# A change to a kernel

A Trainium2 kernel in raw Bass. Each change is traced through the code before it is run; then its result is given, and at the end why.

## The inputs

The reference program's inputs, by name, type and shape:

~~~text
L0_attn_x: float32 [2, 1024, 128]
L0_attn_Wq: float32 [16, 8, 8]
L0_attn_Wk: float32 [16, 8, 8]
L0_attn_Wv: float32 [16, 8, 8]
L0_attn_W_O: float32 [128, 128]
L0_ffn_Wqkv: float32 [6, 128, 3072]
L0_ffn_q_scale: float32 [6, 64]
L0_ffn_k_scale: float32 [6, 64]
L0_ffn_Wo: float32 [6, 1024, 128]
L0_ffn_ln_g: float32 [6, 128]
L0_ffn_ln_b: float32 [6, 128]
L0_ffn_W1: float32 [6, 128, 682]
L0_ffn_b1: float32 [6, 682]
L0_ffn_W2: float32 [6, 341, 128]
L0_ffn_b2: float32 [6, 128]
~~~

## The kernel

This version passes the check below. Parts that the changes do not touch are left out, as marked.

~~~python
from contextlib import ExitStack
import numpy as np
import concourse.bass as bass
from concourse import mybir
F32 = mybir.dt.float32
BF16 = mybir.dt.bfloat16
I32 = mybir.dt.int32
ALU = mybir.AluOpType
ACT = mybir.ActivationFunctionType
AX_X = mybir.AxisListType.X
P = 128
BANK = 512
PAIR = 2 * BANK
# ... lines 14 to 17 left out
A_HEADS = 16
A_DIM = 8
A_SLOT = 32
A_PER_GROUP = P // A_SLOT
A_GROUPS = A_HEADS // A_PER_GROUP
HEADS = 16
HEAD_DIM = 64
HALF = HEAD_DIM // 2
WINDOW = 32
SIM_SCALE = 8.0
INNER = HEADS * HEAD_DIM
CHUNKS = INNER // P
WPT = P // WINDOW
GROUP = 4
def rotary_constants(n):
# ... lines 33 to 41 left out
    tab_c = np.zeros((n, 2, HEAD_DIM), f)
    tab_s = np.zeros((n, 2, HEAD_DIM), f)
# ... lines 44 to 48 left out
def mask_constants():
    i = np.arange(P)
    ident = np.eye(P, dtype=np.float32)
# ... lines 52 to 62 left out
    def wait_ge(self, sem, value):
        if value > self.passed.get(sem.name, 0):
            self.passed[sem.name] = value
            self.engine.wait_ge(sem, value)
class Count:
    def __init__(self):
        self.n = 0
    def up(self, by=1):
        self.n += by
# ... lines 72 to 80 stand in the diff
    x, consts = ins["x"], ins["consts"]
    batches, seq, dim = x.shape
    layers = ins["Wqkv"].shape[0]
    tiles = seq // P
    all_tiles = batches * tiles
    ff = ins["W2"].shape[1]
    ff_rows = [min(P, ff - P * c) for c in range((ff + P - 1) // P)]
    nf = len(ff_rows)
    assert dim == P and ins["Wqkv"].shape[2] == 3 * INNER
# ... lines 90 to 92 left out
    with ExitStack() as ctx:
        def sb(name, shape, dt=F32):
            return ctx.enter_context(nc.sbuf_tensor(name, shape, dt))
        S = {name: ctx.enter_context(nc.semaphore(name)) for name in SEMAPHORES}
        banks = ctx.enter_context(nc.psum_tensor("banks", [P, 4, PAIR], F32))
        ARENA = 37 * PAIR + 8
        arena = sb("arena", [P, ARENA])
        used_words = {"A": 0, "F": 0}
        def carve(owner, words):
            at = used_words[owner]
            used_words[owner] = at + words
            assert used_words[owner] <= ARENA
            return arena[:, at:at + words]
        ident = sb("ident", [P, P])[:, :]
        MASKS = 3 * P + 4 * WINDOW
        cst_b = sb("cst_b", [P, MASKS], BF16)
        ident_b = cst_b[:, 0:P]
        mask_rows, mask_cols = cst_b[:, P:2 * P], cst_b[:, 2 * P:3 * P]
        win_b = sb("win_b", [P, 2, 8, 2 * WINDOW], BF16)
        base_c, base_s = sb("base_c", [P, tiles, 2, HEAD_DIM]), sb("base_s", [P, tiles, 2, HEAD_DIM])
        X = sb("X", [P, all_tiles, P])
# ... lines 114 to 124 left out
        qk_gain = sb("qk_gain", [P, 2, HEAD_DIM])
        tab_cl, tab_sl = sb("tab_cl", [P, tiles, 2, HEAD_DIM]), sb("tab_sl", [P, tiles, 2, HEAD_DIM])
        ss, rn = sb("ss", [P, 2 * HEADS]), sb("rn", [P, 2 * HEADS])
        mx_t, sm_t, rs_o = sb("mx_t", [P, HEADS]), sb("sm_t", [P, HEADS]), sb("rs_o", [P, HEADS])
# ... lines 129 to 155 stand in the diff
        ya = carve("A", seq).rearrange("p (t d) -> p t d", d=P)
        cat = carve("A", all_tiles * P).rearrange("p (t d) -> p t d", d=P)
        def stack(*shape):
            flat = carve("F", int(np.prod(shape)))
            names = " ".join("abc"[:len(shape)])
            return flat.rearrange(f"p ({names}) -> p {names}", **dict(zip("abc", shape))) if len(shape) > 1 else flat
        PTs = [stack(2 * HEADS, P).rearrange("p (s h) q -> p s h q", s=2) for _ in range(2)]
        xfT = [stack(seq + 1) for b in range(batches)]
        PB, QT = stack(HEADS, 2 * WINDOW), stack(CHUNKS, P)
        xsT = [stack(seq + 1) for b in range(batches)]
# ... lines 166 to 177 left out
        stack_in = [ctx.enter_context(nc.semaphore(f"stack{i}")) for i in range(RING)]
        rows_in = [ctx.enter_context(nc.semaphore(f"rows{i}")) for i in range(RING)]
        def of_tile(n):
# ... lines 181 to 192 stand in the diff
            return sum(1 for n in range(i, tile_count, 3) if n % tiles)
        last_on, pair_of, before = {}, {}, {}
        turns = Count()
        def place(use, n_pairs, *readers):
            i = turns.n % n_pairs
# ... lines 198 to 233 stand in the diff
        for s in range(steps):
            if s < n_tiles and s % GROUP == 0:
                place(("xsT", s // GROUP), 4, "xs_ready", 2 * (s // GROUP) + 2)
            if 0 <= s - 7 < n_tiles:
                place(("wo", s - 7), 4, "x_attn", s - 7 + 1)
            if 0 <= s - 6 < n_tiles:
                place(("pv", s - 6), 4, "ot", s - 6 + 1)
# ... lines 241 to 264 left out
        def tensor_program(e):
            w = Once(e)
            def pair(*use):
                if before[use]:
                    w.wait_ge(S[before[use][0]], before[use][1])
                return banks[:, pair_of[use], :]
            def a_project(b):
                ps = pair("a_xT", b)
                w.wait_ge(S["ident_in"], 16)
                w.wait_ge(S["x_norm"], (b + 1) * tiles)
                for t in range(tiles):
                    last = e.transpose(ps[:, P * t:P * (t + 1)], X[:, b * tiles + t, :], ident)
                last.then_inc(S["a_xT"], 1)
                for m in range(2):
                    ps = pair("a_proj", b, m)
                    w.wait_ge(S["a_xnT"], b + 1)
                    w.wait_ge(S["wdiag"], 3)
                    for c in range(seq // BANK):
                        last = e.matmul(ps[:, BANK * c:BANK * (c + 1)], w_diag[m], xnT[:, BANK * c:BANK * (c + 1)],
# ... lines 284 to 342 stand in the diff
                w.wait_ge(S["a_acc"], g + 1)
                for t in range(tiles):
                    last = e.transpose(ps[:, P * t:P * (t + 1)], accT[:, P * t:P * (t + 1)], ident)
                last.then_inc(S["a_accT"], 1)
            def a_output(b):
                ps = pair("a_out", b)
                w.wait_ge(S["a_cat"], (b + 1) * A_GROUPS)
                w.wait_ge(S["wout_in"], 16)
                for t in range(tiles):
                    last = e.matmul(ps[:, P * t:P * (t + 1)], cat[:, b * tiles + t, :], w_out_a, start=True, stop=True)
# ... lines 353 to 380 stand in the diff
                if l:
                    w.wait_ge(S["x_ff"], G - batches * halves + 1)
                for k in range(GROUP):
                    last = e.transpose(ps[:, P * k:P * (k + 1)], X[:, b * tiles + half * GROUP + k, :], ident)
                last.then_inc(S["xsT"], 1)
            def project(n):
                l, b, t = of_tile(n)
                for m in range(2):
                    ps = pair("proj", n, m)
                    w.wait_ge(S["qk_in"], 16 * (l + 1))
                    w.wait_ge(S["xs_ready"], 2 * (n // GROUP) + 2)
                    for c in range(2):
                        at = m * INNER + BANK * c
# ... lines 394 to 403 left out
            def score(n):
# ... lines 405 to 424 left out
                for c in range(2):
                    at = 2 * INNER + BANK * c
# ... lines 427 to 462 left out
            def ff_back(G):
# ... lines 464 to 466 left out
                for k in range(GROUP):
                    at = (half * GROUP + k) * P
# ... lines 469 to 476 left out
            def ff_up(G):
                l, b, half = of_group(G)
                for c, n in enumerate(ff_rows):
                    ps = pair("f3", G, c)
                    w.wait_ge(S["xft"], G + 1)
                    for m in range(2):
                        at = m * ff + P * c
# ... lines 484 to 513 left out
        def vector_program(e):
            w = Once(e)
            ln_step, ss_step, mx_step, soft_step, f_step = Count(), Count(), Count(), Count(), Count()
# ... lines 517 to 545 left out
            def a_split(b, m):
                w.wait_ge(S["a_hi"], 2 * b + m + 1)
                w.wait_ge(S["a_lo"], 2 * b + m)
                e.tensor_tensor(rest, banks[:, pair_of["a_proj", b, m], :], parts[:, 0, :], ALU.subtract).then_inc(S["a_rest"], 1)
# ... lines 550 to 570 stand in the diff
                w.wait_ge(S["a_accT"], g + 1)
                w.wait_ge(S["a_cat"], g)
                e.reciprocal(a_sum, psv[:, :, :, A_DIM]).then_inc(S["a_recip"], 1)
                w.wait_ge(S["a_recip"], g + 1)
                e.tensor_tensor(
                    cat[:, b * tiles:(b + 1) * tiles, :].rearrange("p t (g j d) -> p t g j d", j=A_PER_GROUP, d=A_DIM)[:, :, g % A_GROUPS],
                    psv[:, :, :, 0:A_DIM], a_sum.unsqueeze(3).to_broadcast([P, tiles, A_PER_GROUP, A_DIM]),
                    ALU.mult).then_inc(S["a_cat"], 1)
            def a_output(b):
                w.wait_ge(S["a_out"], b + 1)
                w.wait_ge(S["xa_in"], 16 * (b + 1))
                if b:
                    w.wait_ge(S["ya_out"], 16 * b)
                e.tensor_tensor(ya.rearrange("p t d -> p (t d)"), banks[:, pair_of["a_out", b], :],
                                xa.rearrange("p t d -> p (t d)"), ALU.add).then_inc(S["a_y"], 1)
            for b in range(batches):
# ... lines 587 to 594 left out
                e.tensor_scalar(ln_v[:, 0:tiles], mean_var[:, 0:tiles, 1], EPS, None, ALU.add).then_inc(S["ln_step"], ln_step.up())
                ln_rsqrt(tiles, S["ln_step"], ln_step)
                for i in range(tiles):
                    e.tensor_scalar(xb[:, i, :], xb[:, i, :], mean_var[:, i, 0:1], ln_r[:, i:i + 1], ALU.subtract,
                                    ALU.mult).then_inc(S["x_norm"], 1)
                w.wait_ge(S["x_norm"], (b + 1) * tiles)
                if b == 0:
                    w.wait_ge(S["masks_in"], 16)
                    e.tensor_copy(cst_b[:, :], cst[:, 0:MASKS]).then_inc(S["masks_b"], 1)
                    w.wait_ge(S["masks_b"], 1)
                    for m in range(2):
                        at = 3 * P + 2 * WINDOW * m
                        e.tensor_copy(win_b[:, m, :, :], cst_b[:, at:at + 2 * WINDOW].unsqueeze(1).to_broadcast([P, 8, 2 * WINDOW])
                                      ).then_inc(S["masks_b"], 1)
                    for m in range(2):
# ... lines 610 to 630 stand in the diff
            def norms(n):
                w.wait_ge(S["sq"], 2 * n + 2)
                w.wait_ge(S["rn"], n)
                w.wait_ge(S["rc"], 2 * n)
                e.tensor_reduce(ss[:, :], qk_sq.rearrange("p m (h d) -> p (m h) d", d=HEAD_DIM), AX_X, ALU.add).then_inc(S["ss_sum"], 1)
                w.wait_ge(S["ss_sum"], n + 1)
                e.tensor_scalar(ss[:, :], ss[:, :], NORM_FLOOR ** 2, None, ALU.max).then_inc(S["ss_step"], ss_step.up())
                w.wait_ge(S["ss_step"], ss_step.n)
                e.tensor_scalar(rs_h[:, :], ss[:, :].bitcast(I32), 1, None, ALU.logical_shift_right).then_inc(S["ss_step"], ss_step.up())
                w.wait_ge(S["ss_step"], ss_step.n)
                e.tensor_scalar(rn[:, :].bitcast(I32), rs_h[:, :], -1.0, RSQRT_MAGIC, ALU.mult, ALU.add).then_inc(S["seed"], 1)
# ... lines 642 to 645 left out
                    e.tensor_tensor(qk_rot[:, m, :], qk_rot[:, m, :], qk_sw[:, m, :], ALU.add).then_inc(S["rot"], 1)
# ... lines 647 to 665 left out
            def subtract(n):
# ... lines 667 to 674 left out
            def rotate(n):
                l, b, t = of_tile(n)
                raw = qk_raw[n % 2]
# ... lines 678 to 741 left out
            w.wait_ge(S["ya_back"], 16)
            for t0 in range(0, all_tiles, GROUP):
                g = slice(t0, t0 + GROUP)
                w.wait_ge(S["x_ff"], n_groups - (all_tiles - t0) // GROUP + 1)
                e.tensor_tensor(YA[:, g, :], X[:, g, :], YA[:, g, :], ALU.add).then_inc(S["final"], 1)
        def scalar_program(e):
            w = Once(e)
# ... lines 749 to 755 stand in the diff
                w.wait_ge(S["a_proj"], 2 * b + m + 1)
                if m or b:
                    w.wait_ge(S["parts0_out"], 16 * (b + m))
                    w.wait_ge(S["parts1_out"], 16 * b)
                e.copy(parts[:, 0, :], banks[:, pair_of["a_proj", b, m], :]).then_inc(S["a_hi"], 1)
# ... lines 761 to 816 stand in the diff
                l, b, half = of_group(G)
                c0 = half * GROUP * P
                ps = banks[:, pair_of["xsT", G], :]
                w.wait_ge(S["xsT"], G + 1)
                w.wait_ge(S["v_proj"], max(0, GROUP * (G - 2)))
                w.wait_ge(S["proj"], max(0, 2 * GROUP * (G - 2)))
                e.copy(xsT[b][0:64, c0:c0 + GROUP * P], ps[0:64, 0:GROUP * P]).then_inc(S["xs_ready"], 1)
                e.copy(xsT[b][64:P, c0 + 1:c0 + 1 + GROUP * P], ps[64:P, 0:GROUP * P]).then_inc(S["xs_ready"], 1)
            def project(n):
                raw = qk_raw[n % 2]
# ... lines 827 to 900 left out
                    turn(s - 2)
                if s < n_tiles:
                    project(s)
# ... lines 904 to 921 stand in the diff
                w.wait_ge(S["tabs_in"], 32)
                w.wait_ge(S["rc"], 2 * all_tiles * l)
                w.wait_ge(S["sw"], 4 * all_tiles * l)
                e.tensor_tensor(tab_cl[:, :, :, :], base_c[:, :, :, :],
                                qk_gain[:, :, :].unsqueeze(1).to_broadcast([P, tiles, 2, HEAD_DIM]), ALU.mult).then_inc(S["tab_c"], 1)
                for d, o in ((0, HALF), (HALF, 0)):
# ... lines 928 to 937 stand in the diff
                w.wait_ge(S["zero_xs"], b + 1)
                e.memset(xfT[b][HEAD_DIM:P, 0:1], 0.0).then_inc(S["zero_xf"], 1)
                w.wait_ge(S["zero_xf"], b + 1)
            for i, PT in enumerate(PTs):
                e.memset(PT, 0.0).then_inc(S["zero_pt"], 1)
                w.wait_ge(S["zero_pt"], i + 1)
            def norms(n):
                y, v, t = rn[:, :], ss[:, :], rs_g[:, :]
                w.wait_ge(S["seed"], n + 1)
                for i in range(3):
                    e.tensor_tensor(t, y, y, ALU.mult).then_inc(S["newton"], newton.up())
                    w.wait_ge(S["newton"], newton.n)
                    e.tensor_tensor(t, t, v, ALU.mult).then_inc(S["newton"], newton.up())
                    w.wait_ge(S["newton"], newton.n)
                    e.tensor_scalar(t, t, -0.5, 1.5, ALU.mult, ALU.add).then_inc(S["newton"], newton.up())
# ... lines 953 to 959 left out
            def rotate(n):
                l, b, t = of_tile(n)
                raw = qk_raw[n % 2]
# ... lines 963 to 978 left out
                    e.tensor_copy(KT[n % 2][:, :, 0:WINDOW], KT[(n - 1) % 2][:, :, P:P + WINDOW]).then_inc(S["kp"], 1)
# ... lines 980 to 1001 left out
        def sync_program(e):
            w = Once(e)
            def load_layer(l):
# ... lines 1005 to 1011 left out
                for c, n in enumerate(ff_rows):
                    e.dma_start(w_2[s][0:n, c, :], ins["W2"][l, P * c:P * c + n, :]).then_inc(done, 16)
                    for m in range(2):
                        at = m * ff + P * c
# ... lines 1016 to 1021 left out
                w.wait_ge(S["proj"], 2 * all_tiles * l)
                e.dma_start(w_qkv[:, 0:2 * INNER], ins["Wqkv"][l, :, 0:2 * INNER]).then_inc(S["qk_in"], 16)
            def load_v(l):
                w.wait_ge(S["v_proj"], all_tiles * l)
                e.dma_start(w_qkv[:, 2 * INNER:3 * INNER], ins["Wqkv"][l, :, 2 * INNER:3 * INNER]).then_inc(S["v_in"], 16)
            def load_gains(l):
                w.wait_ge(S["tab_s"], 2 * l)
                w.wait_ge(S["tab_c"], l)
                for m, name in enumerate(("q_scale", "k_scale")):
                    e.dma_start(qk_gain[:, m, :], ins[name][l:l + 1, :].to_broadcast([P, HEAD_DIM])).then_inc(S[f"gain{m}_in"], 16)
            def load_stacks(g):
                b = g // A_GROUPS
                for j in range(A_PER_GROUP):
# ... lines 1035 to 1042 stand in the diff
                        rows = slice(ROWS // PARTS * s, ROWS // PARTS * (s + 1))
                        e.dma_start(QS[slot][rows, :], q[:, s:s + 1, :].to_broadcast([A_DIM, PARTS, seq])).then_inc(stack_in[slot], 16)
                    e.dma_start(KS[slot][0:ROWS, :], k.rearrange("d r n -> (d r) n").unsqueeze(0).to_broadcast([PARTS, ROWS // PARTS, seq])
                                ).then_inc(stack_in[slot], 16)
            def store_parts(b):
                for m in range(2):
# ... lines 1049 to 1059 stand in the diff
                e.dma_start(xa, x[b].rearrange("(e t) d -> e t d", t=tiles)).then_inc(S["xa_in"], 16)
                w.wait_ge(S["a_y"], b + 1)
                e.dma_start(scratch[b].rearrange("(e t) d -> e t d", t=tiles), ya).then_inc(S["ya_out"], 16)
            for b in range(batches):
                e.dma_start(X[:, b * tiles:(b + 1) * tiles, :], x[b].rearrange("(t p) d -> p t d", p=P)
                            ).then_inc(S["x_in" if b == 0 else "x_in1"], 16)
            e.dma_start(ident, consts[:, 0:P]).then_inc(S["ident_in"], 16)
            e.dma_start(cst, consts).then_inc(S["masks_in"], 16)
            for m, name in enumerate(("Wq", "Wk", "Wv")):
                e.dma_start(w_rows[m], ins[name].rearrange("h d e -> (h d) e")).then_inc(S["wa_in"], 16)
            e.dma_start(w_out_a, ins["W_O"]).then_inc(S["wout_in"], 16)
            w.wait_ge(S["ones_set"], 1)
            for slot in range(RING):
                e.dma_start(KS[slot][ROWS:ROWS + PARTS, :], ones_b[0:PARTS, :]).then_inc(S["ones_out"], 16)
            store_parts(0)
            for g in range(3):
                load_stacks(g)
            for tab, src in ((base_c, ins["tab_c"]), (base_s, ins["tab_s"])):
                e.dma_start(tab[:, :, :, :], src.rearrange("(t p) m d -> p t m d", p=P)).then_inc(S["tabs_in"], 16)
            load_layer(0)
            load_layer(1)
# ... lines 1081 to 1099 stand in the diff
                if t:
                    w.wait_ge(S["v_ready"], n)
                    e.dma_start(Vp[n % 3][0:WINDOW, :], V[(n - 1) % 3][P - WINDOW:P, :]).then_inc(vp_head_in[n % 3], 16)
                w.wait_ge(S["v_ready"], n + 1)
                e.dma_start(Vp[n % 3][WINDOW:P, :], V[n % 3][0:P - WINDOW, :]).then_inc(vp_body_in[n % 3], 16)
            w.wait_ge(S["ya_out"], 16 * batches)
# ... lines 1106 to 1118 left out
            w.wait_ge(S["ss_sum"], n_tiles)
# ... lines 1120 to 1125 left out
            w.wait_ge(S["out_done"], 16 * all_tiles // GROUP)
# ... lines 1127 to 1136 left out
def kernel(**inputs):
# ... lines 1138 to 1140 left out
    arrays = {short: np.ascontiguousarray(inputs[name]) for name, short in NAMES.items()}
    shape = arrays["x"].shape
    arrays["consts"] = mask_constants()
    arrays["tab_c"], arrays["tab_s"] = rotary_constants(shape[1])
    ins = {n: nc.dram_tensor(n, a.shape, mybir.dt.from_np(a.dtype), kind="ExternalInput").ap() for n, a in arrays.items()}
    out = nc.dram_tensor("out", shape, F32, kind="ExternalOutput").ap()
    scratch = nc.dram_tensor("scratch", shape, F32, kind="Internal").ap()
    parts_dram = nc.dram_tensor("parts_dram", [shape[0], 2, P, 3, shape[1]], BF16, kind="Internal").ap()
    build(nc, ins, out, scratch, parts_dram)
    result = run_bass_kernel_spmd(nc, [arrays], core_ids=[0])
    return result.results[0]["out"]
~~~

## The check

Each version is built for the chip and then run in the instruction-level simulator with its race detector on. The run must end, and the outputs must be finite and agree with the reference within bounds. A version can fail by a data race, a semaphore race, a deadlock, NaN or inf, wrong values, a read of memory that it has not written, or a refusal by the build. The simulator fills memory that was never written with NaN and refuses most reads of bytes that still belong to an earlier tile. The race detector takes semaphore waits and drains, with what follows from them, as order. Queue order serves between TensorE's matmuls and transposes, except in the row-tile case below; on another engine it does not order a compute instruction's write after an earlier compute instruction's read, whatever the distance. It also counts as data races, when nothing orders them, two engines on one PSUM bank and 32-partition quadrant, reads included; two matmuls from different row tiles of one tiling mode into one bank and quadrant; and two Pool instructions in which different Q7 cores both read or both write the same 16 partitions, the cores being counted from each operand's start partition. A wait on an engine's compute instruction covers its earlier compute instructions. Most reads of SBUF or PSUM bytes last written under another tensor's name are refused, padding included.

## Change 1, to the kernel above

~~~diff
--- before.py
+++ after.py
@@ -72,9 +72,9 @@
         return by
 SEMAPHORES = """x_in x_in1 ident_in masks_in wa_in wout_in tabs_in w0_in w1_in qk_in v_in gain0_in gain1_in ones_out
 parts0_out parts1_out xa_in ya_out ya_back out_done
-ln_step x_norm masks_b wdiag ones_set a_xT a_xnT a_proj a_hi a_rest a_mid a_lo a_vproj a_va a_va_ones
-a_sc a_max a_mT a_mhi a_mrest a_mmid a_mlo a_wsc a_exp a_gather a_acc a_accT a_recip a_cat a_out a_y
-tab_c tab_s w_zero zero_pt zero_xs zero_xf xsT xs_ready proj raw sq ss_sum ss_step seed newton rn qn sw rc rot tk tq kt_ready qt_ready kp
+ln_step x_norm masks_b wdiag ones_set a_xT a_xnT a_proj a_hi a_rest a_mid a_lo a_vproj a_va va_set
+a_sc a_max a_mstep a_mlo a_mT a_mrows a_wsc a_exp a_gather a_acc a_accT a_recip a_cat a_out a_y
+tab_c tab_s zero_pt zero_xs zero_xf xsT xs_ready proj raw sq ss_sum ss_step seed newton rn qn sw rc rot tk tq kt_ready qt_ready kp
 sc mx sub v_proj v_ready vp_first ex soft bt pt pv ot wo x_attn
 f_xT xf_ready f_T f_step xf_norm f_nT xft h gel u f_out x_add x_ff final""".split()
 def build(nc, ins, out, scratch, parts_dram):
@@ -129,27 +129,37 @@
         PARTS = 3
         ROWS = A_DIM * PARTS * PARTS
         RING = 3 * A_PER_GROUP
-        LEAD = tiles * A_PER_GROUP + 13
         a_groups = batches * A_GROUPS
-        per_group = tiles * A_PER_GROUP
-        items = a_groups * per_group
+        MAX_UNITS, WEIGH_UNITS = [], []
+        for t in range(tiles):
+            n = seq - P * t
+            per_unit = 1 if n > BANK else 2 if n > BANK // 2 else 4
+            for j in range(0, A_PER_GROUP, per_unit):
+                MAX_UNITS.append((tiles - 1 - t, j, per_unit))
+                WEIGH_UNITS.append((t, j, per_unit))
+        UNITS = len(WEIGH_UNITS)
+        last_unit = [max(u for u in range(UNITS) if WEIGH_UNITS[u][0] == t) for t in range(tiles)]
+        units = a_groups * UNITS
+        LEAD = UNITS + 8
+        MAXIMA_AT, TAIL, ROW_DMAS = 2, 10, PARTS
         QS = [carve("A", seq // 2).bitcast(BF16) for _ in range(RING)]
         KS = [carve("A", seq // 2).bitcast(BF16) for _ in range(RING)]
         cst = carve("A", MASKS + A_HEADS * A_DIM)
         own_head = cst[:, MASKS:].rearrange("p (h d) -> p h d", d=A_DIM)
-        w_diag = [carve("A", P) for m in range(2)]
-        w_pad = carve("A", A_HEADS * A_SLOT).rearrange("p (h d) -> p h d", d=A_SLOT)
+        w_diag = [carve("A", P) for m in range(3)]
         xnT = carve("A", seq)
         parts = carve("A", PARTS * seq // 2).bitcast(BF16).rearrange("p (s n) -> p s n", s=PARTS)
         rest = carve("A", seq)
         m_neg = [carve("A", tiles * A_PER_GROUP).rearrange("p (t j) -> p t j", j=A_PER_GROUP) for _ in range(2)]
-        m_parts = [carve("A", PARTS * seq // 2).bitcast(BF16).rearrange("p (s n) -> p s n", s=PARTS) for _ in range(2)]
-        m_rest = carve("A", seq)
+        M_ROWS = A_PER_GROUP * PARTS * tiles
+        m_parts = [carve("A", M_ROWS // 2).bitcast(BF16).rearrange("p (j s t) -> p j s t", j=A_PER_GROUP, s=PARTS) for _ in range(2)]
+        m_rows = [carve("A", P // 2).bitcast(BF16) for _ in range(2)]
+        m_rest = carve("A", tiles * A_PER_GROUP).rearrange("p (j t) -> p j t", j=A_PER_GROUP)
         ones_b = carve("A", seq // 2).bitcast(BF16)
         w_rows = [carve("A", A_DIM) for _ in range(3)]
         w_out_a = carve("A", P)
         VA = carve("A", tiles * A_HEADS * A_SLOT).rearrange("p (t h d) -> p t h d", h=A_HEADS, d=A_SLOT)
-        pt_ring = [carve("A", seq) for _ in range(4)]
+        pt_ring = [carve("A", A_PER_GROUP * seq).rearrange("p (j q) -> p j q", j=A_PER_GROUP) for _ in range(2)]
         accT = carve("A", seq)
         a_sum = carve("A", tiles * A_PER_GROUP).rearrange("p (t j) -> p t j", j=A_PER_GROUP)
         xa = carve("A", seq).rearrange("p (t d) -> p t d", d=P)
@@ -181,12 +191,12 @@
             return n // all_tiles, n // tiles % batches, n % tiles
         def of_group(G):
             return G // (batches * halves), G // halves % batches, G % halves
-        def max_item(k):
-            r = k % per_group
-            return k // per_group, tiles - 1 - r // A_PER_GROUP, r % A_PER_GROUP
-        def weigh_item(k):
-            r = k % per_group
-            return k // per_group, r // A_PER_GROUP, r % A_PER_GROUP
+        def unit_of(u, table):
+            t, j, many = table[u % UNITS]
+            return u // UNITS, t, j, many, PAIR // many
+        def quad_at(s):
+            s -= 2
+            return [(s // UNITS, t) for t in range(tiles) if s >= 0 and s < units and s % UNITS == last_unit[t]]
         def slot_of(g, j):
             return (g * A_PER_GROUP + j) % RING
         def heads_loaded(tile_count, i):
@@ -198,36 +208,33 @@
             turns.up()
             pair_of[use], before[use] = i, last_on.get(i)
             last_on[i] = readers
-        for b in range(batches):
-            if b == 0:
-                place(("a_xT", b), 3, "a_xnT", b + 1)
-                for m in range(2):
-                    place(("a_proj", b, m), 3, "a_rest", 2 * b + m + 1)
-                for t in range(tiles):
-                    place(("a_vproj", b, t), 3, "a_va", b * tiles + t + 1)
-        for s in range(-LEAD, items):
+        place(("a_xT", 0), 3, "a_xnT", 1)
+        for m in range(2):
+            place(("a_proj", 0, m), 3, "a_rest", m + 1)
+        place(("a_vproj", 0), 3, "a_va", 1)
+        for s in range(-LEAD, units + TAIL):
             k = s + LEAD
-            if k < items:
+            if k < units:
                 place(("a_sc", k), 3, "a_max", k + 1)
-                if k % per_group == per_group - 1:
-                    g = k // per_group
-                    place(("a_mT", g), 3, "a_mrest", g + 1)
-                    if g % A_GROUPS == A_GROUPS - 3 and g // A_GROUPS + 1 < batches:
-                        b = g // A_GROUPS + 1
-                        place(("a_xT", b), 3, "a_xnT", b + 1)
-                        for m in range(2):
-                            place(("a_proj", b, m), 3, "a_rest", 2 * b + m + 1)
-            if s >= 0:
+            g, at = divmod(k - MAXIMA_AT, UNITS)
+            if at == UNITS - 1 and 0 <= g < a_groups:
+                place(("a_mT", g), 3, "a_mrows", g + 1)
+                if g % A_GROUPS == A_GROUPS - 3 and g // A_GROUPS + 1 < batches:
+                    b = g // A_GROUPS + 1
+                    place(("a_xT", b), 3, "a_xnT", b + 1)
+                    for m in range(2):
+                        place(("a_proj", b, m), 3, "a_rest", 2 * b + m + 1)
+            if 0 <= s < units:
                 place(("a_wsc", s), 3, "a_exp", s + 1)
-                if s % per_group == per_group - 1:
-                    g = s // per_group
+            g, at = s // UNITS - 1, s % UNITS
+            if g >= 0:
+                b = g // A_GROUPS
+                if at == 2 and g % A_GROUPS == A_GROUPS - 1 and b + 1 < batches:
+                    place(("a_vproj", b + 1), 3, "a_va", b + 2)
+                if at == 4:
                     place(("a_accT", g), 3, "a_cat", g + 1)
-                    if g % A_GROUPS == A_GROUPS - 1:
-                        b = g // A_GROUPS
-                        place(("a_out", b), 3, "a_y", b + 1)
-                        if b + 1 < batches:
-                            for t in range(tiles):
-                                place(("a_vproj", b + 1, t), 3, "a_va", (b + 1) * tiles + t + 1)
+                if at == 8 and g % A_GROUPS == A_GROUPS - 1:
+                    place(("a_out", b), 3, "a_y", b + 1)
         last_on[3] = ("a_acc", a_groups)
         turns.n = 0
         steps = n_tiles + 7 + 5
@@ -284,59 +291,59 @@
                                         start=True, stop=True)
                     last.then_inc(S["a_proj"], 1)
             def a_project_v(b):
+                ps = pair("a_vproj", b)
+                w.wait_ge(S["a_xnT"], b + 1)
                 for t in range(tiles):
-                    ps = pair("a_vproj", b, t)
-                    w.wait_ge(S["a_xnT"], b + 1)
-                    e.matmul(ps[:, 0:BANK], xnT[:, P * t:P * (t + 1)], w_pad.rearrange("p h d -> p (h d)"),
-                             start=True, stop=True).then_inc(S["a_vproj"], 1)
+                    last = e.matmul(ps[:, P * t:P * (t + 1)], xnT[:, P * t:P * (t + 1)], w_diag[2], start=True, stop=True)
+                last.then_inc(S["a_vproj"], 1)
             def a_scores(k):
-                g, qt, j = max_item(k)
+                g, qt, j0, many, apart = unit_of(k, MAX_UNITS)
                 n = P * (qt + 1)
-                slot = slot_of(g, j)
                 ps = pair("a_sc", k)
                 w.wait_ge(S["masks_b"], 1)
-                w.wait_ge(stack_in[slot], 64 * (g // 3 + 1))
-                for c in range((n + BANK - 1) // BANK):
-                    end = min(n, BANK * (c + 1))
-                    e.matmul(ps[:, BANK * c:end], QS[slot][0:ROWS, P * qt:P * (qt + 1)], KS[slot][0:ROWS, BANK * c:end],
-                             start=True, stop=True)
-                e.matmul(ps[:, n - P:n], ident_b, mask_rows, start=False, stop=True,
-                         skip_group_check=True).then_inc(S["a_sc"], 1)
+                for i in range(many):
+                    slot, at = slot_of(g, j0 + i), apart * i
+                    w.wait_ge(stack_in[slot], 64 * (g // 3 + 1))
+                    for c in range((n + BANK - 1) // BANK):
+                        end = min(n, BANK * (c + 1))
+                        e.matmul(ps[:, at + BANK * c:at + end], QS[slot][0:ROWS, P * qt:P * (qt + 1)],
+                                 KS[slot][0:ROWS, BANK * c:end], start=True, stop=True)
+                    last = e.matmul(ps[:, at + n - P:at + n], ident_b, mask_rows, start=False, stop=True, skip_group_check=True)
+                last.then_inc(S["a_sc"], 1)
             def a_maxima_out(g):
                 ps = pair("a_mT", g)
-                w.wait_ge(S["a_max"], (g + 1) * per_group)
-                for t in range(tiles):
-                    last = e.transpose(ps[0:A_PER_GROUP, P * t:P * (t + 1)], m_neg[g % 2][:, t, :], ident)
-                last.then_inc(S["a_mT"], 1)
+                w.wait_ge(S["a_mlo"], g + 1)
+                e.matmul(ps[0:M_ROWS, 0:P], m_parts[g % 2].rearrange("p j s t -> p (j s t)"), ident_b,
+                         start=True, stop=True).then_inc(S["a_mT"], 1)
             def a_weigh(s):
-                g, kt, j = weigh_item(s)
-                q0 = P * kt
-                slot = slot_of(g, j)
+                g, kt, j0, many, apart = unit_of(s, WEIGH_UNITS)
+                q0, n = P * kt, seq - P * kt
                 ps = pair("a_wsc", s)
-                w.wait_ge(rows_in[slot], 48 * (g // 3 + 1))
                 w.wait_ge(S["ones_out"], 16 * RING)
+                for i in range(many):
+                    slot, at = slot_of(g, j0 + i), apart * i
+                    w.wait_ge(rows_in[slot], 16 * ROW_DMAS * (g // 3 + 1))
+                    for c in range((n + BANK - 1) // BANK):
+                        end = min(n, BANK * (c + 1))
+                        e.matmul(ps[:, at + BANK * c:at + end], KS[slot][0:ROWS + PARTS, q0:q0 + P],
+                                 QS[slot][0:ROWS + PARTS, q0 + BANK * c:q0 + end], start=True, stop=True)
+                    last = e.matmul(ps[:, at:at + P], ident_b, mask_cols, start=False, stop=True, skip_group_check=True)
+                last.then_inc(S["a_wsc"], 1)
+            def a_gather(g, kt):
+                q0, quad = P * kt, g * tiles + kt
+                w.wait_ge(S["a_va"], g // A_GROUPS + 1)
+                w.wait_ge(S["va_set"], 2)
+                w.wait_ge(S["a_exp"], g * UNITS + last_unit[kt] + 1)
+                if kt == 0 and g:
+                    w.wait_ge(S["a_acc"], g)
                 for c in range(seq // BANK):
                     if q0 < BANK * (c + 1):
                         s0 = max(q0, BANK * c)
-                        last = e.matmul(ps[:, s0:BANK * (c + 1)], KS[slot][0:ROWS + PARTS, P * kt:P * (kt + 1)],
-                                        QS[slot][0:ROWS + PARTS, s0:BANK * (c + 1)], start=True, stop=True)
-                        if s0 == q0:
-                            last = e.matmul(ps[:, q0:q0 + P], ident_b, mask_cols, start=False, stop=True,
+                        for j in range(A_PER_GROUP):
+                            h = g % A_GROUPS * A_PER_GROUP + j
+                            last = e.matmul(banks[A_SLOT * j:A_SLOT * (j + 1), 3, s0:BANK * (c + 1)], VA[:, kt, h, :],
+                                            pt_ring[quad % 2][:, j, s0 - q0:BANK * (c + 1) - q0], start=kt == 0, stop=True,
                                             skip_group_check=True)
-                last.then_inc(S["a_wsc"], 1)
-            def a_gather(s):
-                g, kt, j = weigh_item(s)
-                h = g % A_GROUPS * A_PER_GROUP + j
-                q0 = P * kt
-                if s % per_group == 0 and g:
-                    w.wait_ge(S["a_acc"], g)
-                w.wait_ge(S["a_va_ones"], g // A_GROUPS + 1)
-                w.wait_ge(S["a_exp"], s + 1)
-                for c in range(seq // BANK):
-                    if q0 < BANK * (c + 1):
-                        s0 = max(q0, BANK * c)
-                        last = e.matmul(banks[A_SLOT * j:A_SLOT * (j + 1), 3, s0:BANK * (c + 1)], VA[:, kt, h, :],
-                                        pt_ring[s % 4][:, s0:BANK * (c + 1)], start=kt == 0, stop=True, skip_group_check=True)
                 last.then_inc(S["a_gather"], 1)
             def a_group_out(g):
                 ps = pair("a_accT", g)
@@ -353,28 +360,28 @@
                 last.then_inc(S["a_out"], 1)
             a_project(0)
             a_project_v(0)
-            for s in range(-LEAD, items):
+            for s in range(-LEAD, units + TAIL):
                 k = s + LEAD
-                if k < items:
+                if k < units:
                     a_scores(k)
-                    if k % per_group == per_group - 1:
-                        g = k // per_group
-                        a_maxima_out(g)
-                        if g % A_GROUPS == A_GROUPS - 3 and g // A_GROUPS + 1 < batches:
-                            a_project(g // A_GROUPS + 1)
-                if s >= 0:
+                g, at = divmod(k - MAXIMA_AT, UNITS)
+                if at == UNITS - 1 and 0 <= g < a_groups:
+                    a_maxima_out(g)
+                    if g % A_GROUPS == A_GROUPS - 3 and g // A_GROUPS + 1 < batches:
+                        a_project(g // A_GROUPS + 1)
+                if 0 <= s < units:
                     a_weigh(s)
-                    if s % per_group >= 2:
-                        a_gather(s - 2)
-                    if s % per_group == per_group - 1:
-                        a_gather(s - 1)
-                        a_gather(s)
-                        g = s // per_group
+                for of, kt in quad_at(s):
+                    a_gather(of, kt)
+                g, at = s // UNITS - 1, s % UNITS
+                if g >= 0:
+                    b = g // A_GROUPS
+                    if at == 2 and g % A_GROUPS == A_GROUPS - 1 and b + 1 < batches:
+                        a_project_v(b + 1)
+                    if at == 4:
                         a_group_out(g)
-                        if g % A_GROUPS == A_GROUPS - 1:
-                            a_output(g // A_GROUPS)
-                            if g // A_GROUPS + 1 < batches:
-                                a_project_v(g // A_GROUPS + 1)
+                    if at == 8 and g % A_GROUPS == A_GROUPS - 1:
+                        a_output(b)
             def shift_in(G):
                 l, b, half = of_group(G)
                 ps = pair("xsT", G)
@@ -550,21 +557,27 @@
                 w.wait_ge(S["a_mid"], 2 * b + m + 1)
                 e.tensor_tensor(parts[:, 2, :], rest, parts[:, 1, :], ALU.subtract).then_inc(S["a_lo"], 1)
             def a_maximum(k):
-                g, qt, j = max_item(k)
+                g, qt, j0, many, apart = unit_of(k, MAX_UNITS)
                 n = P * (qt + 1)
                 w.wait_ge(S["a_sc"], k + 1)
-                if k % per_group == 0 and g >= 2:
-                    w.wait_ge(S["a_mT"], g - 1)
-                e.tensor_reduce(m_neg[g % 2][:, qt, j:j + 1], banks[:, pair_of["a_sc", k], 0:n], AX_X, ALU.max,
-                                negate=True).then_inc(S["a_max"], 1)
+                if g >= 2:
+                    w.wait_ge(S["a_mlo"], g - 1)
+                e.tensor_reduce(m_neg[g % 2][:, qt, j0:j0 + many],
+                                banks[:, pair_of["a_sc", k], :].rearrange("p (j n) -> p j n", j=many)[:, :, 0:n],
+                                AX_X, ALU.max, negate=True).then_inc(S["a_max"], 1)
             def a_maxima_split(g):
-                four = slice(0, A_PER_GROUP)
+                m = m_neg[g % 2].rearrange("p t j -> p j t")
                 mp = m_parts[g % 2]
-                w.wait_ge(S["a_mhi"], g + 1)
+                w.wait_ge(S["a_max"], (g + 1) * UNITS)
+                w.wait_ge(S["a_mT"], max(0, g - 1))
+                e.tensor_copy(mp[:, :, 0, :], m).then_inc(S["a_mstep"], 1)
+                w.wait_ge(S["a_mstep"], 3 * g + 1)
                 w.wait_ge(S["a_mlo"], g)
-                e.tensor_tensor(m_rest[four], banks[four, pair_of["a_mT", g], :], mp[four, 0, :], ALU.subtract).then_inc(S["a_mrest"], 1)
-                w.wait_ge(S["a_mmid"], g + 1)
-                e.tensor_tensor(mp[four, 2, :], m_rest[four], mp[four, 1, :], ALU.subtract).then_inc(S["a_mlo"], 1)
+                e.tensor_tensor(m_rest, m, mp[:, :, 0, :], ALU.subtract).then_inc(S["a_mstep"], 1)
+                w.wait_ge(S["a_mstep"], 3 * g + 2)
+                e.tensor_copy(mp[:, :, 1, :], m_rest).then_inc(S["a_mstep"], 1)
+                w.wait_ge(S["a_mstep"], 3 * g + 3)
+                e.tensor_tensor(mp[:, :, 2, :], m_rest, mp[:, :, 1, :], ALU.subtract).then_inc(S["a_mlo"], 1)
             def a_group_cat(g):
                 b = g // A_GROUPS
                 psv = banks[:, pair_of["a_accT", g], :].rearrange("p (t j c) -> p t j c", j=A_PER_GROUP, c=A_SLOT)
@@ -610,21 +623,21 @@
                         if m:
                             w.wait_ge(S["parts0_out"], 16)
                         a_split(0, m)
-            for s in range(-LEAD, items):
+            for s in range(-LEAD, units + TAIL):
                 k = s + LEAD
-                if k < items:
+                if k < units:
                     a_maximum(k)
-                    if k % per_group == per_group - 1:
-                        g = k // per_group
-                        a_maxima_split(g)
-                        if g % A_GROUPS == A_GROUPS - 3 and g // A_GROUPS + 1 < batches:
-                            b = g // A_GROUPS + 1
-                            for m in range(2):
-                                a_split(b, m)
-                if s >= 0 and s % per_group == per_group - 1:
-                    g = s // per_group
-                    a_group_cat(g)
-                    if g % A_GROUPS == A_GROUPS - 1:
+                    if k % UNITS == UNITS - 1:
+                        a_maxima_split(k // UNITS)
+                g, at = divmod(k - MAXIMA_AT, UNITS)
+                if at == UNITS - 1 and 0 <= g < a_groups and g % A_GROUPS == A_GROUPS - 3 and g // A_GROUPS + 1 < batches:
+                    for m in range(2):
+                        a_split(g // A_GROUPS + 1, m)
+                g, at = s // UNITS - 1, s % UNITS
+                if g >= 0:
+                    if at == 5:
+                        a_group_cat(g)
+                    if at == 9 and g % A_GROUPS == A_GROUPS - 1:
                         a_output(g // A_GROUPS)
             w.wait_ge(S["ya_out"], 16 * batches)
             w.wait_ge(S["a_y"], batches)
@@ -749,7 +762,7 @@
             def a_copy_x(b):
                 w.wait_ge(S["a_xT"], b + 1)
                 if b:
-                    w.wait_ge(S["a_vproj"], b * tiles)
+                    w.wait_ge(S["a_vproj"], b)
                     w.wait_ge(S["a_proj"], 2 * b)
                 e.copy(xnT, banks[:, pair_of["a_xT", b], :]).then_inc(S["a_xnT"], 1)
             def a_split(b, m):
@@ -761,56 +774,50 @@
                 w.wait_ge(S["a_rest"], 2 * b + m + 1)
                 e.copy(parts[:, 1, :], rest).then_inc(S["a_mid"], 1)
             def a_copy_v(b):
-                for t in range(tiles):
-                    w.wait_ge(S["a_vproj"], b * tiles + t + 1)
-                    if b:
-                        w.wait_ge(S["a_gather"], b * A_GROUPS * per_group)
-                        w.wait_ge(S["a_va_ones"], b)
-                    e.copy(VA[:, t, :, :].rearrange("p h d -> p (h d)"), banks[:, pair_of["a_vproj", b, t], 0:BANK]
-                           ).then_inc(S["a_va"], 1)
-            def a_maxima_split(g):
-                four = slice(0, A_PER_GROUP)
-                mp = m_parts[g % 2]
+                w.wait_ge(S["a_vproj"], b + 1)
+                w.wait_ge(S["va_set"], 2)
+                w.wait_ge(S["a_gather"], b * A_GROUPS * tiles)
+                e.copy(VA[:, :, :, 0:A_DIM], banks[:, pair_of["a_vproj", b], :].rearrange("p (t h d) -> p t h d", t=tiles, d=A_DIM)
+                       ).then_inc(S["a_va"], 1)
+            def a_maxima_rows(g):
                 w.wait_ge(S["a_mT"], g + 1)
                 if g >= 2:
                     for j in range(A_PER_GROUP):
-                        w.wait_ge(rows_in[slot_of(g - 2, j)], 48 * ((g - 2) // 3 + 1))
-                e.copy(mp[four, 0, :], banks[four, pair_of["a_mT", g], :]).then_inc(S["a_mhi"], 1)
-                w.wait_ge(S["a_mrest"], g + 1)
-                e.copy(mp[four, 1, :], m_rest[four]).then_inc(S["a_mmid"], 1)
+                        w.wait_ge(rows_in[slot_of(g - 2, j)], 16 * ROW_DMAS * ((g - 2) // 3 + 1))
+                e.copy(m_rows[g % 2][0:M_ROWS, :], banks[0:M_ROWS, pair_of["a_mT", g], 0:P]).then_inc(S["a_mrows"], 1)
             def a_exp(s):
-                g, kt, j = weigh_item(s)
-                q0 = P * kt
+                g, kt, j0, many, apart = unit_of(s, WEIGH_UNITS)
+                n, quad = seq - P * kt, g * tiles + kt
                 w.wait_ge(S["a_wsc"], s + 1)
-                if s >= 4:
-                    w.wait_ge(S["a_gather"], s - 3)
-                e.activation(pt_ring[s % 4][:, q0:seq], banks[:, pair_of["a_wsc", s], q0:seq], ACT.Exp,
+                w.wait_ge(S["a_gather"], max(0, quad - 1))
+                e.activation(pt_ring[quad % 2][:, j0:j0 + many, 0:n],
+                             banks[:, pair_of["a_wsc", s], :].rearrange("p (j n) -> p j n", j=many)[:, :, 0:n], ACT.Exp,
                              scale=float(A_DIM) ** -0.5).then_inc(S["a_exp"], 1)
             def a_copy_sums(g):
-                w.wait_ge(S["a_gather"], (g + 1) * per_group)
+                w.wait_ge(S["a_gather"], (g + 1) * tiles)
                 w.wait_ge(S["a_accT"], g)
                 e.copy(accT, banks[:, 3, :]).then_inc(S["a_acc"], 1)
             a_copy_x(0)
             for m in range(2):
                 a_split(0, m)
             a_copy_v(0)
-            for s in range(-LEAD, items):
-                k = s + LEAD
-                if k < items and k % per_group == per_group - 1:
-                    g = k // per_group
-                    a_maxima_split(g)
+            for s in range(-LEAD, units + TAIL):
+                g, at = divmod(s + LEAD - MAXIMA_AT, UNITS)
+                if at == UNITS - 1 and 0 <= g < a_groups:
+                    a_maxima_rows(g)
                     if g % A_GROUPS == A_GROUPS - 3 and g // A_GROUPS + 1 < batches:
                         b = g // A_GROUPS + 1
                         a_copy_x(b)
                         for m in range(2):
                             a_split(b, m)
-                if s >= 0:
+                if 0 <= s < units:
                     a_exp(s)
-                    if s % per_group == per_group - 1:
-                        g = s // per_group
+                g, at = s // UNITS - 1, s % UNITS
+                if g >= 0:
+                    if at == 2:
                         a_copy_sums(g)
-                        if g % A_GROUPS == A_GROUPS - 1 and g // A_GROUPS + 1 < batches:
-                            a_copy_v(g // A_GROUPS + 1)
+                    if at == 3 and g % A_GROUPS == A_GROUPS - 1 and g // A_GROUPS + 1 < batches:
+                        a_copy_v(g // A_GROUPS + 1)
             w.wait_ge(S["ya_out"], 16 * batches)
             w.wait_ge(S["zero_xs"], batches)
             def shift_in(G):
@@ -904,18 +911,16 @@
         def gpsimd_program(e):
             w = Once(e)
             newton = Count()
-            e.memset(w_pad, 0.0).then_inc(S["w_zero"], 1)
-            w.wait_ge(S["w_zero"], 1)
+            e.memset(VA, 0.0).then_inc(S["va_set"], 1)
+            w.wait_ge(S["va_set"], 1)
+            e.memset(VA[:, :, :, A_DIM:A_DIM + 1], 1.0).then_inc(S["va_set"], 1)
+            w.wait_ge(S["va_set"], 2)
             w.wait_ge(S["wa_in"], 48)
             w.wait_ge(S["masks_in"], 16)
             for m in range(3):
-                dst = w_pad[:, :, 0:A_DIM] if m == 2 else w_diag[m].rearrange("p (h d) -> p h d", d=A_DIM)
-                e.tensor_tensor(dst, w_rows[m].unsqueeze(1).to_broadcast([P, A_HEADS, A_DIM]), own_head, ALU.mult
+                e.tensor_tensor(w_diag[m].rearrange("p (h d) -> p h d", d=A_DIM), w_rows[m].unsqueeze(1).to_broadcast([P, A_HEADS, A_DIM]), own_head, ALU.mult
                                 ).then_inc(S["wdiag"], 1)
             e.memset(ones_b[0:PARTS, :], 1.0).then_inc(S["ones_set"], 1)
-            def a_ones(b):
-                w.wait_ge(S["a_va"], (b + 1) * tiles)
-                e.memset(VA[:, :, :, A_DIM:A_DIM + 1], 1.0).then_inc(S["a_va_ones"], 1)
             def load_tables(l):
                 w.wait_ge(S["gain0_in"], 16 * (l + 1))
                 w.wait_ge(S["gain1_in"], 16 * (l + 1))
@@ -928,10 +933,7 @@
                     e.tensor_tensor(tab_sl[:, :, :, d:d + HALF], base_s[:, :, :, d:d + HALF],
                                     qk_gain[:, :, o:o + HALF].unsqueeze(1).to_broadcast([P, tiles, 2, HALF]), ALU.mult
                                     ).then_inc(S["tab_s"], 1)
-            a_ones(0)
             load_tables(0)
-            for b in range(1, batches):
-                a_ones(b)
             w.wait_ge(S["ya_out"], 16 * batches)
             for b in range(batches):
                 e.memset(xsT[b][HEAD_DIM:P, 0:1], 0.0).then_inc(S["zero_xs"], 1)
@@ -1035,8 +1037,7 @@
                     h = g % A_GROUPS * A_PER_GROUP + j
                     slot = slot_of(g, j)
                     q, k = (parts_dram[b, m, A_DIM * h:A_DIM * (h + 1), :, :] for m in range(2))
-                    if g >= 3:
-                        w.wait_ge(S["a_wsc"], (g - 3) * per_group + (tiles - 1) * A_PER_GROUP + j + 1)
+                    w.wait_ge(S["a_wsc"], max(0, (g - 2) * UNITS))
                     w.wait_ge(S["parts0_out"], 16 * (b + 1))
                     w.wait_ge(S["parts1_out"], 16 * (b + 1))
                     for s in range(PARTS):
@@ -1049,11 +1050,13 @@
                     w.wait_ge(S["a_lo"], 2 * b + m + 1)
                     e.dma_start(parts_dram[b, m], parts).then_inc(S[f"parts{m}_out"], 16)
             def store_rows(g):
-                w.wait_ge(S["a_mlo"], g + 1)
+                w.wait_ge(S["a_mrows"], g + 1)
                 for j in range(A_PER_GROUP):
                     slot = slot_of(g, j)
-                    for s in range(PARTS):
-                        e.dma_start(QS[slot][ROWS + s:ROWS + s + 1, :], m_parts[g % 2][j:j + 1, s, :]).then_inc(rows_in[slot], 16)
+                    for p in range(PARTS):
+                        at = (j * PARTS + p) * tiles
+                        e.dma_start(QS[slot][ROWS + p:ROWS + p + 1, :].rearrange("o (t q) -> o t q", q=P),
+                                    m_rows[g % 2][at:at + tiles, :].unsqueeze(0)).then_inc(rows_in[slot], 16)
             def a_output(b):
                 if b:
                     w.wait_ge(S["a_y"], b)
@@ -1081,19 +1084,18 @@
             load_qk(0)
             load_v(0)
             load_gains(0)
-            for s in range(-LEAD, items):
-                k = s + LEAD
-                if k < items and k % per_group == per_group - 1:
-                    g = k // per_group
+            for s in range(-LEAD, units + TAIL):
+                g, at = divmod(s + LEAD - MAXIMA_AT, UNITS)
+                if at == UNITS - 1 and 0 <= g < a_groups:
                     store_rows(g)
                     if g % A_GROUPS == A_GROUPS - 3 and g // A_GROUPS + 1 < batches:
                         store_parts(g // A_GROUPS + 1)
-                if s >= 0 and s % per_group == per_group - 1:
-                    g = s // per_group
-                    if g % A_GROUPS == A_GROUPS - 1:
+                g, at = s // UNITS - 1, s % UNITS
+                if g >= 0:
+                    if at == 0 and g + 3 < a_groups:
+                        load_stacks(g + 3)
+                    if at == 9 and g % A_GROUPS == A_GROUPS - 1:
                         a_output(g // A_GROUPS)
-                    if g + 3 < a_groups:
-                        load_stacks(g + 3)
             def values_shifted(n):
                 l, b, t = of_tile(n)
                 w.wait_ge(S["pv"], max(0, n - 2))
~~~

### Trace

**Step 1. The hunks in order.**
- Semaphores: `a_va_ones`, `w_zero`, `a_mhi`, `a_mrest` and `a_mmid` go. `va_set`, `a_mstep` and `a_mrows` come.
- Carving: unit tables, `w_diag[2]`, `m_rows`, smaller `m_parts` and `m_rest`, and `pt_ring` as two four-head slots.
- Placement: three rotating PSUM pairs, pair 3 for sums, at new step positions.
- TensorE: batched scores and weighing, a matmul transpose of the maxima, and gathers per key tile.
- VectorE: a multi-head maximum and the whole split of the maxima.
- ScalarE: `a_copy_v` in one copy, `a_maxima_rows`, a batched `a_exp`.
- Pool: `VA` memset and ones once, three `w_diag` products.
- Sync: `load_stacks` wait, row DMAs, loop positions.

**Step 2. Constants and space.** `e.copy(xnT, banks[...])` makes seq 1024, so tiles = 8. Two batches are taken, which `x_in` and `x_in1` suggest. Tiles 0 to 3 give four units each, 4 and 5 two each, 6 and 7 one each. UNITS is 22, units 176, LEAD 30, and `last_unit` is 3, 7, 11, 15, 17, 19, 20, 21. In words, QS and KS take 12288, `cst` 640, `w_diag` 384, then `xnT`, `parts` and `rest` 3584. The maxima buffers take 320, `ones_b` 512, weights 152, `VA` 4096, `pt_ring` 8192. `accT`, `a_sum`, `xa` and `ya` take 3104, `cat` 2048. The total is 35320 against 37896.

**Step 3. Several heads in one bank?** At qt = 1 the unit has many = 4, apart = 256, n = 256, so heads 0 and 1 share a bank. Each head issues `start=True` and then its mask with `start=False` before the next head starts. The Trainium skill's PSUM page says a first-matmul flag clears bits and not data, so head 0's finished sum survives. For n = 1024 the two chunks lie in separate banks, and the mask finds its own bank's bits set. The views read only `0:n` of each head, all written.

**Step 4. Pair rotation.** Placement order is sc, mT, xT, proj 0, proj 1, wsc, vproj, accT, out, which is the TensorE order. In a plain step, sc(s) reuses the pair of wsc(s-2) and wsc(s) reuses that of the preceding score. At step 26 accT reuses wsc(25), whose exponent needs seven gathers. Gather 6 was issued at step 22. Step 28's score then needs `a_cat`, which VectorE reaches at step 27 after the maximum of a score already issued. Step 32's score after `a_out` at 96 in the same phase likewise finds `a_y` at phase 9. No cycle appears.

**Step 5. The exponent ring.** `a_exp` waits for `quad - 1` gathers, which covers quad-2, the slot's former user. Unit 21 is quad 7 and needs gather 5, issued at step 21. Unit 22 is quad 8 and needs gather 6, at step 22. TensorE needs exp(22) only later. Gather waits `a_exp` at `g * UNITS + last_unit[kt] + 1`, and reads columns `s0-q0` upward, inside `0:n`. Ring accesses are ordered both ways.

**Step 6. Sums and batch turn.** The last gather of group 3 is at step 89. `a_project_v(1)` is at 90, `a_copy_v(1)` at 91 waits 32 gathers, and the next gather at 93 waits `a_va` 2. `a_copy_sums(3)` at 90 precedes that gather through `a_acc`. TAIL = 10 reaches phase 9 for group 7 at s = 185. `VA` columns 9 to 31 stay zero, and column 8 stays one because the copy writes only `0:A_DIM` after `va_set` reaches 2.

**Step 7. Does the second batch's split stall?** At step 15, TensorE issues mT(1), then the projection of batch 1. ScalarE copies x and splits. VectorE splits in the same step. Sync passes `store_rows(1)` and reaches `store_parts(1)`, so `parts0_out` can reach 32 for the second split. `xnT` is overwritten after `a_vproj` 1 and `a_proj` 2. These waits are all satisfiable.

**Step 8. Maxima buffers.** Group 2's maximum waits `a_mlo` 1, so group 0's reads of `m_neg` are finished. `mp[:, :, 0, :]` waits `a_mT` g-1, covering the transpose two groups back. `m_rest` waits `a_mlo` g. Three `a_mstep` increments per group match 3g+1 to 3g+3. The operands are [P, 4, 8] throughout. The matmul gives 96 rows of 128, row `(j*3+s)*8+t`; bf16 values times identity are exact. `m_rows` is rewritten after all four slots of g-2 reach 48 per round.

**Step 9. Stacks.** `load_stacks(3)` waits `a_wsc` 22, so all of group 0 is read before its slots are rewritten. It stands at sync step 22, and group 3's first score is at step 36. `store_rows(3)` is at step 59, behind that wait, so the QS row overwrite is ordered too. Stack counts are 64 per round and row counts 48, awaited only in full.

**Step 10. Is the row DMA's source legal?** The lines are `m_rows[g % 2][at:at + tiles, :].unsqueeze(0)` into `"o (t q) -> o t q"`. Element (0, t, q) is row `at+t`, column q, placed at column 128t+q: logically right. The source has a leading dim of size 1 and then a dim stepping whole partitions. The Trainium skill's DMA page warns that a non-leading partition step is mis-addressed, partition being taken from dim 0. If the size-1 dim is kept as dim 0, the read runs along one partition beyond `arena`, and bad rows enter QS. If it is dropped in lowering, t leads and the access is ordinary. The printed lines do not show which, and the skill does not say for a size-1 leading dim. This stays open.

**Step 11. Remaining places.** No printed line still uses a removed semaphore. `w_diag[2]` is covered by the `wdiag` 3 wait earlier on TensorE. Later stacks in `arena` start behind `ya_out`, which follows all gathers. Lines 1106 to 1118 and 1120 to 1125 are left out, so what stands there is unseen.

**Step 12. Weighing.** Ordering, counts, space and values close. The one exposed access is the row DMA's source pattern; were it taken literally, an out-of-range read would come first, ahead of wrong values. Its logical elements agree with `at = (j * PARTS + p) * tiles`, and a unit dim carries no step of its own. The forecast is a pass, with that doubt kept.

Verdict before the run: it passes the check (chance of passing: 66 in 100).

### Result

The version was refused by the build.

~~~text
ValueError: I-30106: neuron-cc cannot compile the DMA traced at kernel.py:1058. Its source access pattern on arena is [[1, 1], [75792, 8], [1, 128]] ([step, count] in elements, after Bass reshaped it to match the other side), starting at element 34112. Dim 0 has a step of 1, but dim 0 on SB visits partitions, which are 75792 elements apart in this tensor. To stay inside one partition, make that partition dim 0 with a count of 1 and put the steps in later dims, for example tile[p : p + 1, :].rearrange("o (a b) -> o a b", b=...). To visit several partitions, step a multiple of 75792 elements, or issue one DMA for each step of dim 0.
  line 1152, in kernel: result = run_bass_kernel_spmd(nc, [arrays], core_ids=[0])
~~~

## Trying a fix

Step 10 found it: `unsqueeze(0)` leaves `[1, 1]` as dim 0 in the message's `[[1, 1], [75792, 8], [1, 128]]`, so the step of 75792, one partition of `arena`, stands in dim 1. A repair needs one DMA per tile, and `ROW_DMAS` counting them.

~~~diff
--- before.py
+++ after.py
@@ -142,5 +142,5 @@
         units = a_groups * UNITS
         LEAD = UNITS + 8
-        MAXIMA_AT, TAIL, ROW_DMAS = 2, 10, PARTS
+        MAXIMA_AT, TAIL, ROW_DMAS = 2, 10, PARTS * tiles
         QS = [carve("A", seq // 2).bitcast(BF16) for _ in range(RING)]
         KS = [carve("A", seq // 2).bitcast(BF16) for _ in range(RING)]
@@ -1056,6 +1056,7 @@
                     for p in range(PARTS):
                         at = (j * PARTS + p) * tiles
-                        e.dma_start(QS[slot][ROWS + p:ROWS + p + 1, :].rearrange("o (t q) -> o t q", q=P),
-                                    m_rows[g % 2][at:at + tiles, :].unsqueeze(0)).then_inc(rows_in[slot], 16)
+                        for t in range(tiles):
+                            e.dma_start(QS[slot][ROWS + p:ROWS + p + 1, P * t:P * (t + 1)],
+                                        m_rows[g % 2][at + t:at + t + 1, :]).then_inc(rows_in[slot], 16)
             def a_output(b):
                 if b:
~~~

Each DMA now moves 128 elements from one partition to one partition, so no later dim steps partitions. With 8 tiles a slot gets 24 DMAs per group, and both waits follow through `ROW_DMAS`: 384 per round, 1152 after three. The bytes and their order are unchanged, as are the guards on `m_rows` and `QS`. The refusal came at the build, so a run-time fault may still hide behind it; the traced waits make that the smaller chance. Chance of passing: 80 in 100.

The patched version failed with a data race.

~~~text
RaceCondition: Serialization hazard (Pool instruction with Q7 core 4 writing SBUF partitions 64-79 then Pool instruction with Q7 core 0 writing SBUF partitions 64-79): the earlier instruction is Pool instruction #14 and engine Pool is only synchronized with Pool instructions through #11 when the current instruction issues; two Q7 cores both reading, or both writing, the same 16 SBUF partitions at the same time can corrupt data and hang the Pool engine (seen on trn2 hardware). Make the Pool engine wait for the earlier instruction's completion before it issues the current one.
Earlier instruction:
I-26517 :  PL TensorTensor out=[dt.float32@tab_sl_set+32:[[1024, 128], [64, 16], [1, 32]]] in=[dt.float32@base_s_set+32:[[1024, 128], [64, 16], [1, 32]], dt.float32@qk_gain_set:[[128, 128], [0, 8], [64, 2], [1, 32]]] op=AluOpType.mult  update:S[tab_s]++1
Current instruction:
[cut]
~~~

### A second try, on top of the first

The run shows the first fault gone: the build accepts the row DMAs, and a race that the refusal hid now shows. Pool #14 is the second `tab_sl` product of `load_tables(0)`, in which core 4 writes partitions 64-79. The current instruction is cut; the next printed Pool write is `e.memset(xsT[b][HEAD_DIM:P, 0:1], 0.0)`, whose core 0 starts at partition 64. Before it Pool waits only for `ya_out`. Formerly `a_ones(1)` followed the tables, and the second batch's gathers waited for its `a_va_ones`, so `ya_out` at 32 covered the products. The change removed it; the chain now reaches Pool only through #11, `ones_b` by the order of the lines. A repair needs a wait for `tab_s` 2 before the memsets. The later `zero_xs` and `zero_xf` waits already order the following memsets.

~~~diff
--- before.py
+++ after.py
@@ -935,4 +935,5 @@
                                     ).then_inc(S["tab_s"], 1)
             load_tables(0)
+            w.wait_ge(S["tab_s"], 2)
             w.wait_ge(S["ya_out"], 16 * batches)
             for b in range(batches):
~~~

`load_tables(0)` raises `tab_s` twice, in the loop over `d`, so the count 2 is reached by Pool's own issued instructions and cannot deadlock. Waiting on the second product covers the first and `tab_c` too. Increments of later layers come after this wait in Pool's program. What remains is a fault in a later phase that this race hid, perhaps in lines left out; the phase before it has largely run. Chance of passing: 86 in 100.

The patched version passed the check.

The pass confirms that both faults were real and that the patch cures them for the check. It was not run on a chip. The new wait adds only the order the memsets lacked; no run shows it necessary apart from the row patch. Given up is part of the batching: a slot gets 24 row DMAs per group in place of 3. One DMA per tile is one repair, not the only one that the rule allows: the blocking could also be done on the DRAM side.

## Why change 1 failed

The deciding rule is the message's: on SBUF, dim 0 visits partitions and must carry their step. Earlier each row came from one partition, `m_parts[g % 2][j:j + 1, s, :]`, so none was regrouped.

For the second fault, the Trainium skill's GPSIMD page says that consecutive Pool instructions are no barrier between Q7 cores. Since cores count from the start partition, core 4 of the `tab_sl` product and core 0 of an instruction that starts at partition 64 both write partitions 64-79, so order is needed between them, which `a_ones(1)` had supplied indirectly.

On a chip. The build refuses this version, so no program exists and nothing reaches a chip.

The trace in hindsight. Step 10 reached the right line and the right rule, then left it open, saying the printed lines do not show whether the size-1 dim is kept. The line itself writes `unsqueeze(0)`, which places that dim first, and the destination keeps a leading `o`, so nothing printed removes it. The rule that step 10 quotes names any non-leading dim that steps whole partitions, so a leading dim of size 1 is no exception to it. Step 12 then kept the doubt but leaned on "a unit dim carries no step of its own", which was assumed unchecked. Its forecast of an out-of-range read was wrong too, since the build refuses the pattern before any run.

Step 11 looked for uses of removed semaphores, but not for order that the removed `a_ones` had carried into Pool. The race in the second run shows that order was needed, so step 12's statement that ordering closes was too strong. The patched version supplies the missing wait.

Step 4 has a slip as well: the score that reuses the pair of `a_out`, placed at step 96, is step 98's, not step 32's. The conclusion there is not affected, because VectorE issues `a_y` at step 97.

To carry over. When a DMA regroups SBUF partitions into one row, write its pattern as [step, count] with every `unsqueeze` included, and check that dim 0 alone carries the partition step. If it does not, do the blocking on the DRAM side or with separate DMAs. When a change removes an instruction, list the order that its waits and increments carried to later ones, on its own engine too.
